# A change to a kernel

A Trainium2 kernel in raw Bass. Each change is traced through the code before it is run; then its result is given, and at the end why.

## The inputs

From the reference program:

~~~python
kernel_name = 'mk_macaron_d2_jaxref_r8_2c658b'
~~~

The reference program's inputs, by name, type and shape:

~~~text
L0_attn_x: float32 [8, 512, 128]
L0_attn_ln_gamma: float32 [128]
L0_attn_ln_beta: float32 [128]
L0_attn_in_proj_w: float32 [128, 512]
L0_attn_conv_w: float32 [256, 4]
L0_attn_conv_b: float32 [256]
L0_attn_x_proj_w: float32 [256, 40]
L0_attn_dt_proj_w: float32 [8, 256]
L0_attn_dt_proj_b: float32 [256]
L0_attn_A_log: float32 [256, 16]
L0_attn_D: float32 [256]
L0_attn_out_proj_w: float32 [256, 128]
L0_attn_glu_w: float32 [128, 256]
L0_attn_glu_b: float32 [256]
L0_ffn_W_gate: float32 [128, 8]
L0_ffn_W1: float32 [8, 128, 512]
L0_ffn_b1: float32 [8, 512]
L0_ffn_W2: float32 [8, 512, 128]
L0_ffn_b2: float32 [8, 128]
L1_attn_Wqkv: float32 [384, 128]
L1_attn_bqkv: float32 [384]
L1_attn_Wout: float32 [128, 128]
L1_attn_bout: float32 [128]
L1_ffn_w1s: float32 [128, 512]
L1_ffn_w2s: float32 [128, 512]
L1_ffn_w3s: float32 [512, 128]
L1_ffn_W1: float32 [8, 128, 512]
L1_ffn_W2: float32 [8, 128, 512]
L1_ffn_W3: float32 [8, 512, 128]
L1_ffn_Wg: float32 [128, 8]
~~~

## The kernel

This version passes the check below. Parts that the changes do not touch are left out, as marked.

~~~python
from contextlib import ExitStack
import numpy as np
import concourse.bass as bass
from concourse import mybir
F32 = mybir.dt.float32
F32R = mybir.dt.float32r
ALU = mybir.AluOpType
ACT = mybir.ActivationFunctionType
AX = mybir.AxisListType
NSEQ, SEQ, D = 8, 512, 128
P = 128
NT = SEQ // P
EPS = 1e-5
E = 8
HID = 512
HC = HID // P
# ... lines 17 to 19 left out
HD = D // HEADS
HG = 4
QB = 32
PAD = WIN // 2
KW = 96
ENGINES = ("pe", "act", "dve", "pool", "sp")
HEADROOM = 1 << 14
class Sems:
    def __init__(self, nc, ctx):
        self.nc, self.ctx = nc, ctx
# ... lines 30 to 40 stand in the diff
    def add(self, engine, name, emit, after=()):
# ... lines 42 to 100 stand in the diff
    for k, s in enumerate(main.steps):
        out.append(s)
        while j < m and (j + 1) * n <= (k + 1) * m:
            out.append(side.steps[j])
            j += 1
    out += side.steps[j:]
    main.steps = out
    return main
def tokens(dram, g):
    return dram[bass.ds(g * SEQ, SEQ), :].rearrange("(k p) d -> p k d", p=P)
def group_of(i, par, ahead=0):
    if i is None:
        return par
    g = i * 2 + (par + ahead)
    if par + ahead >= 2:
        g = (i * 2 + 2) % NSEQ
    return g
def layernorm(st, n, src, dst, T, after, write_after=""):
    stats, mv, sd, rs = T["stats"], T["mv"], T["sd"], T["rs"]
    def bn(eng, i):
        for k in range(NT):
            x = eng.bn_stats(stats[:, k, :], src[:, k, :])
        return x
    def agg(eng, i):
        eng.memset(T["tick"][:], 0.0)
        for k in range(NT):
            x = eng.bn_aggr(mv[:, k, :], stats[:, k, :])
        return x
    def norm(eng, i):
        for k in range(NT):
            x = eng.tensor_scalar(dst[:, k, :], src[:, k, :], mv[:, k, 0:1], rs[:, k:k + 1], ALU.subtract, ALU.mult)
        return x
    st.add("dve", n + ".stats", bn, after)
    st.add("dve", n + ".mv", agg, n + ".stats")
    st.add("act", n + ".sd", lambda eng, i: eng.activation(sd[:], mv[:, :, 1], ACT.Sqrt, bias=T["eps"][:, 0:1]), n + ".mv")
    st.add("dve", n + ".rs", lambda eng, i: eng.reciprocal(rs[:], sd[:]), n + ".sd")
    st.add("dve", n + ".out", norm, n + ".rs " + write_after)
def ln_tiles(sb):
    return dict(stats=sb("stats", [P, NT, 6]), mv=sb("mv", [P, NT, 2]), sd=sb("sd", [P, NT]), rs=sb("rs", [P, NT]), tick=sb("tick", [P, 1]))
def transposes(out, src, ident, n=NT):
    def emit(eng, i):
        for k in range(n):
            x = eng.transpose(out[:, k * P:(k + 1) * P], src[:, k, :], ident[:])
        return x
    return emit
def split_load(st, name, dram, raw, hi, lo, free=""):
# ... lines 147 to 149 left out
def three(eng, out, ahi, alo, bhi, blo, start, stop, skip=False):
    eng.matmul(out, ahi, bhi, start=start, stop=False, skip_group_check=skip)
    eng.matmul(out, ahi, blo, start=False, stop=False, skip_group_check=skip)
    return eng.matmul(out, alo, bhi, start=False, stop=stop, skip_group_check=skip)
def ffn(nc, sems, C, bank, xin, xout, w, gated):
    NE = E + 1 if gated else E
    NU = 2 if gated else 1
    with ExitStack() as ctx:
        def sb(name, shape, dt=F32):
            return ctx.enter_context(nc.sbuf_tensor(name + w["tag"], shape, dt))
        T = ln_tiles(sb)
        T["eps"] = C["eps"]
        up_hi = [sb(f"up_hi{u}", [P, NE, HID], F32R) for u in range(NU)]
        up_lo = [sb(f"up_lo{u}", [P, NE, HID], F32R) for u in range(NU)]
# ... lines 164 to 167 left out
            b1, b1_rows = sb("b1", [P, E, HC]), sb("b1_rows", [E * HC, P])
            b2 = sb("b2", [E, D])
        xp = sb("xp", [P, NT, D])
        xn = sb("xn", [P, NT, D])
        xT_hi = [sb(f"xT_hi{p}", [P, SEQ], F32R) for p in range(2)]
        xT_lo = [sb(f"xT_lo{p}", [P, SEQ], F32R) for p in range(2)]
        lg = sb("lg", [P, NT, E])
# ... lines 175 to 180 left out
        acc = [sb(f"acc{p}", [P, NT, D]) for p in range(2)]
        NR = 2
        gel = [sb(f"gel{r}", [P, SEQ]) for r in range(NR)] if gated else None
        hf = [sb(f"hf{r}", [P, SEQ]) for r in range(NR)]
        h_hi = [sb(f"h_hi{r}", [P, SEQ], F32R) for r in range(NR)]
        h_lo = [sb(f"h_lo{r}", [P, SEQ], F32R) for r in range(NR)]
        HB = bank[0:4]
        YB = bank[4:6]
        TB, GB = bank[6], bank[7]
        st = Steps()
# ... lines 191 to 198 left out
        for e in range(NE):
            r = n % len(raws)
            raw = raws[r][:].rearrange("p (c d) -> p c d", c=HC)
# ... lines 202 to 210 left out
        def prep(st, par, ahead, q):
            n = f"p{q}"
            last = lambda name: "" if ahead == 0 else name
# ... lines 214 to 221 left out
            def gate(eng, i):
                for k in range(NT):
                    t = slice(k * P, (k + 1) * P)
                    x = three(eng, GB[:, k * E:(k + 1) * E], xT_hi[q][:, t], xT_lo[q][:, t], wg_hi[:], wg_lo[:], True, True)
                return x
# ... lines 227 to 235 left out
            if gated:
# ... lines 237 to 242 left out
                st.add("dve", n + ".mk", lambda eng, i: eng.tensor_tensor(mk[q][:, :, 1:E], sel[:, :, 1:E], sel[:, :, 0:E - 1], ALU.subtract), n + ".m0")
            else:
                st.add("dve", n + ".sel", lambda eng, i: eng.tensor_tensor(sel[:], lg[:], top[:, :, 1:2].to_broadcast([P, NT, E]), ALU.is_ge), n + ".top")
                st.add("dve", n + ".sub", lambda eng, i: eng.tensor_tensor(lg[:], lg[:], top[:, :, 0:1].to_broadcast([P, NT, E]), ALU.subtract), n + ".sel")
                st.add("act", n + ".exp", lambda eng, i: eng.activation(ex[:], lg[:], ACT.Exp), n + ".sub")
                st.add("dve", n + ".pick", lambda eng, i: eng.tensor_tensor(ex[:], ex[:], sel[:], ALU.mult), n + ".exp")
                st.add("dve", n + ".sum", lambda eng, i: eng.reduce_sum(den[:], ex[:], AX.X), n + ".pick")
                st.add("dve", n + ".rec", lambda eng, i: eng.reciprocal(den[:], den[:]), n + ".sum")
                st.add("dve", n + ".wsum", lambda eng, i: eng.tensor_tensor(ex[:], ex[:], den[:, :, None].to_broadcast([P, NT, E]), ALU.mult), n + ".rec")
                st.add("dve", n + ".mk", lambda eng, i: eng.tensor_scalar(mk[q][:], ex[:], 0.5 / E, None, ALU.mult), n + ".wsum " + wfree)
        if gated:
            for q in range(2):
                st.add("dve", f"shared{q}", lambda eng, i, q=q: eng.memset(mk[q][:, :, E:E + 1], 0.5))
        pre = Steps()
# ... lines 257 to 263 stand in the diff
            jobs = [(e, c) for e in range(NE) for c in range(HC)]
            pn = f"p{q}.mk" + ("@1" if q == 0 else "")
            px = f"p{q}.xlo" + ("@1" if q == 0 else "")
            main.dma(f"acc{q}.x", lambda eng, i, q=q: eng.dma_start(acc[q][:], tokens(xin, group_of(i, q))), f"out{q}@1")
            if not gated:
                def mT(eng, i, q=q):
                    for k in range(NT):
                        x = eng.transpose(GB[0:E, k * P:(k + 1) * P], mk[q][:, k, :], C["ident"][:])
                    return x
                main.add("pe", f"b{q}.T", mT, pn + (f" b{1 - q}.acc" + ("@1" if q == 0 else "")))
                main.add("act", f"b{q}.mT", lambda eng, i: eng.copy(mkT[:], GB[0:E, :]), f"b{q}.T b{1 - q}.mm" + ("@1" if q == 0 else ""))
                def b2mm(eng, i):
                    for k in range(NT):
                        x = eng.matmul(GB[:, k * P:(k + 1) * P], mkT[:, k * P:(k + 1) * P], b2[:], start=True, stop=True)
# ... lines 278 to 288 left out
            def up(j, q=q):
                e, c = jobs[j]
                def emit(eng, i):
                    for u in range(NU):
                        s = slice(c * P, (c + 1) * P)
                        x = three(eng, HB[(j % nb) * NU + u][:], up_hi[u][:, e, s], up_lo[u][:, e, s], xT_hi[q][:], xT_lo[q][:], True, True)
                    return x
                name = f"h{q}.last" if j == len(jobs) - 1 else f"h{q}.{j}"
                main.add("pe", name, emit, px + " " + rd(j, nb))
                r = j % NR
                hn = name
                if gated:
                    main.add("act", f"g{q}.{j}", lambda eng, i: eng.activation(gel[r][:], HB[(j % nb) * NU][:], ACT.Gelu), hn + " " + nm("f", j, NR))
                    main.add("dve", f"f{q}.{j}", lambda eng, i: eng.tensor_tensor(hf[r][:], gel[r][:], HB[(j % nb) * NU + 1][:], ALU.mult), f"g{q}.{j} " + nm("l", j, NR))
                    main.add("act", f"i{q}.{j}", lambda eng, i: eng.copy(h_hi[r][:], hf[r][:]), f"f{q}.{j} " + nm("y", j, NR))
                else:
                    b = b1[:, e, c:c + 1]
                    main.add("act", f"f{q}.{j}", lambda eng, i: eng.activation(hf[r][:], HB[j % nb][:], ACT.Relu, bias=b), hn + " " + nm("l", j, NR))
                    main.add("act", f"i{q}.{j}", lambda eng, i: eng.activation(h_hi[r][:], HB[j % nb][:], ACT.Relu, bias=b), nm("y", j, NR))
                main.add("dve", f"l{q}.{j}", lambda eng, i: eng.tensor_tensor(h_lo[r][:], hf[r][:], h_hi[r][:].bitcast(F32), ALU.subtract), f"i{q}.{j} f{q}.{j} " + nm("y", j, NR))
            def rd(j, nb):
                return nm("f" if gated else "i", j, nb)
            def down(j, q=q):
                e, c = jobs[j]
                r = j % NR
                Y = YB[e % 2]
                def emit(eng, i):
                    for k in range(NT):
                        t = slice(k * P, (k + 1) * P)
                        x = three(eng, Y[:, t], h_hi[r][:, t], h_lo[r][:, t], dn_hi[:, e, c, :], dn_lo[:, e, c, :],
                                  c == 0 and k == 0, c == HC - 1 and k == NT - 1, skip=True)
                    return x
                free = ""
                if c == 0:
                    ee = e - 2
                    if ee >= 0:
                        free = f"a{q}.{ee}"
                    else:
                        ee = NE + ee
                        if NE % 2:
                            ee = NE - 1 if e % 2 == 0 else NE - 2
                        free = (f"acc{1 - q}.last" if ee == NE - 1 else f"a{1 - q}.{ee}") + ("@1" if q == 0 else "")
                main.add("pe", f"y{q}.{j}", emit, f"l{q}.{j} i{q}.{j} " + free)
                if c == HC - 1:
                    def accum(eng, i):
                        for k in range(NT):
                            x = eng.scalar_tensor_tensor(acc[q][:, k, :], Y[:, k * P:(k + 1) * P], mk[q][:, k, e:e + 1], acc[q][:, k, :], ALU.mult, ALU.add)
                        return x
                    prev = (f"acc{q}.x" + ("" if gated else f" b{q}.acc")) if e == 0 else f"a{q}.{e - 1}"
                    main.add("dve", f"acc{q}.last" if e == NE - 1 else f"a{q}.{e}", accum, f"y{q}.{j} {pn} " + prev)
            LEAD = 2
            for j in range(len(jobs) + LEAD):
                if j < len(jobs):
                    up(j)
                if j >= LEAD:
                    down(j - LEAD)
            main.dma(f"out{q}", lambda eng, i, q=q: eng.dma_start(tokens(xout, group_of(i, q)), acc[q][:]), f"acc{q}.last")
            prep(side, q, 1, 1 - q)
            cut = len(main.steps) * 3 // 4
            head, tail = Steps(), main.steps[cut:]
# ... lines 349 to 355 stand in the diff
    st.add("pool", "c.id0", lambda eng, i: eng.memset(C["ident"][:], 0.0))
    st.add("pool", "c.id", lambda eng, i: eng.affine_select(out=C["ident"][:], in_=C["ident"][:], compare_op=ALU.not_equal, fill=1.0,
                                                          base=0, pattern=[[-1, P]], channel_multiplier=1), "c.id0")
    st.add("pool", "c.one", lambda eng, i: eng.memset(C["one"][:], 1.0))
    st.add("pool", "c.eps", lambda eng, i: eng.memset(C["eps"][:], EPS))
    def powers(eng, i):
        for e in range(E):
# ... lines 363 to 369 stand in the diff
                gate=a["L0_ffn_W_gate"], b1=a["L0_ffn_b1"].rearrange("e (c p) -> (e c) p", p=P), b2=a["L0_ffn_b2"])
def ffn1_weights(a):
    def pick(shared, routed):
        return lambda e: a[routed][e] if e < E else a[shared]
    return dict(tag="_f1", up=[pick("L1_ffn_w1s", "L1_ffn_W1"), pick("L1_ffn_w2s", "L1_ffn_W2")],
                down=lambda e: pick("L1_ffn_w3s", "L1_ffn_W3")(e).rearrange("(c p) d -> p c d", p=P), gate=a["L1_ffn_Wg"])
def mamba(nc, sems, C, bank, xin, xout, a):
    with ExitStack() as ctx:
        def sb(name, shape, dt=F32):
            return ctx.enter_context(nc.sbuf_tensor(name + "_m", shape, dt))
        def two(name, shape, dt=F32):
            return [sb(name + str(p), shape, dt) for p in range(2)]
        T = ln_tiles(sb)
# ... lines 383 to 392 left out
        rows = sb("rows", [64, P])
# ... lines 394 to 400 left out
        xp = sb("xp", [P, NT, D])
        xn = sb("xn", [P, NT, D])
        xm = sb("xm", [P, NT, D])
        skip = two("skip", [P, NT, D])
        hT = sb("hT", [P, SEQ])
# ... lines 406 to 424 left out
        SB, SC, SY, SX = bank[0:2], bank[2:4], bank[4:6], bank[6:8]
        GAM, BET, CB, DV, DB, = 0, 1, 2, 4, 6
        st = Steps()
        row = lambda ap: ap.rearrange("(h p) -> h p", p=P)
# ... lines 429 to 438 left out
        for k, (w, at, o0) in enumerate([(w_b, 0, RANK), (w_b, 32, RANK), (w_c, 0, RANK + NST), (w_c, 32, RANK + NST)]):
# ... lines 440 to 459 left out
                    x = eng.tensor_scalar(diag[:, h, k, :], C["ident"][:], conv_w[:, h, k:k + 1], None, ALU.mult)
            return x
        st.add("dve", "diag", taps, "mw7")
        def prep(st, par, ahead, q):
            n = f"p{q}"
            last = lambda name: "" if ahead == 0 else name
# ... lines 466 to 476 left out
            for c in range(2 * NH):
                nm = f"{n}.in{c}"
                X = SX[(c + 1) % 2]
                before = f"{n}.h" if c < 2 else f"{n}.e{c - 2}"
# ... lines 481 to 488 left out
            for h in range(NH):
                X = SX[(h + 1) % 2]
# ... lines 491 to 497 left out
            def proj(X, w, m):
                def emit(eng, i):
                    for h in range(NH):
                        x = eng.matmul(X[0:m, :], w[:, h, :], u[q][:, h, :], start=h == 0, stop=h == NH - 1)
                    return x
# ... lines 503 to 505 left out
            for k, (w, dst) in enumerate(((w_b, bp), (w_c, cp))):
                X = SX[(k + 1) % 2]
# ... lines 508 to 511 left out
            for h in range(NH):
                X = SX[(h + 1) % 2]
                bias = cols[:, DB + h:DB + h + 1]
                st.add("pe", f"{n}.dt{h}", lambda eng, i, h=h, X=X: eng.matmul(X[:], w_dt2[:, h * P:(h + 1) * P], dtr[:], start=True, stop=True),
                       f"{n}.dtr.s {n}.spl0 {n}.spl1")
                vold = f" {n}.sp{h - 1}" if h else last(f" {prev}.sp1{back}")
                st.add("act", f"{n}.v{h}", lambda eng, i, X=X, bias=bias: eng.activation(v[:], X[:], ACT.Identity, bias=bias), f"{n}.dt{h}" + vold)
                st.add("act", f"{n}.a{h}", lambda eng, i: eng.activation(ab[:], v[:], ACT.Abs), f"{n}.v{h}")
                st.add("act", f"{n}.x{h}", lambda eng, i: eng.activation(ab[:], ab[:], ACT.Exp, scale=-1.0), f"{n}.a{h}")
                st.add("act", f"{n}.l{h}", lambda eng, i: eng.activation(ab[:], ab[:], ACT.Ln, bias=C["one"][:, 0:1]), f"{n}.x{h}")
                st.add("dve", f"{n}.sp{h}", lambda eng, i, h=h: eng.scalar_tensor_tensor(dt[q][:, h, :], v[:], 0.0, ab[:], ALU.max, ALU.add), f"{n}.l{h} " + free)
                st.add("dve", f"{n}.du{h}", lambda eng, i, h=h: eng.tensor_tensor(du[q][:, h, :], dt[q][:, h, :], u[q][:, h, :], ALU.mult), f"{n}.sp{h}")
        T["actick"] = sb("actick", [P, 1])
        pre = Steps()
        prep(pre, 0, 0, 0)
# ... lines 527 to 533 stand in the diff
            ready = f"p{q}.du1 p{q}.spl1 p{q}.spl0" if q else "p0.du1@1 p0.spl1@1 p0.spl0@1"
            jobs = [(n, h) for n in range(NST) for h in range(NH)]
            NJ = len(jobs)
            def nm(kind, j, dj, total):
                k = j - dj
                return f"{kind}{q}.{k}" if k >= 0 else f"{kind}{1 - q}.{k + total}" + ("@1" if q == 0 else "")
            def bcast(n, q=q):
                def emit(eng, i):
                    eng.matmul(SB[n % 2][:], sel[:, n, :], bp[q][:], start=True, stop=True)
                    return eng.matmul(SC[n % 2][:], sel[:, n, :], cp[q][:], start=True, stop=True)
                main.add("pe", f"bc{q}.{n}", emit, ready + " " + nm("ph", 2 * n + 1, 4, NJ))
# ... lines 545 to 586 left out
            for k2 in range(2):
                G = SC[k2][:].rearrange("p (k c) -> p k c", k=2)
                main.add("act", f"sg{q}.{k2}", (lambda G, k2: lambda eng, i: eng.activation(sg[:, 2 * k2:2 * k2 + 2, :], G[:, :, D:2 * D], ACT.Sigmoid))(G, k2),
                         f"gl{q} go{1 - q}.1{other}")
                main.add("dve", f"go{q}.{k2}", (lambda G, k2, q: lambda eng, i: eng.tensor_tensor(o[q][:, 2 * k2:2 * k2 + 2, :], G[:, :, 0:D], sg[:, 2 * k2:2 * k2 + 2, :], ALU.mult))(G, k2, q),
                         f"sg{q}.{k2} st{q}@1")
            main.add("dve", f"fin{q}", (lambda q: lambda eng, i: eng.tensor_tensor(o[q][:], o[q][:], skip[q][:], ALU.add))(q), f"go{q}.0 go{q}.1")
            main.dma(f"st{q}", (lambda q: lambda eng, i: eng.dma_start(tokens(xout, group_of(i, q)), o[q][:]))(q), f"fin{q}")
            prep(side, q, 1, 1 - q)
            cut = len(main.steps) * 3 // 4
            head = Steps()
            head.steps = main.steps[4:cut]
# ... lines 599 to 605 stand in the diff
    BB = 4
    HB = NB // 2
    VW = HG * HD + 1
    with ExitStack() as ctx:
        def sb(name, shape, dt=F32):
            return ctx.enter_context(nc.sbuf_tensor(name + "_a", shape, dt))
        T = ln_tiles(sb)
        T["eps"] = C["eps"]
        w_q, w_k = sb("w_q", [P, HG, P]), sb("w_k", [P, HG, P])
        w_v, w_o = sb("w_v", [P, D]), sb("w_o", [P, D])
        b_rows, b_cols = sb("b_rows", [2 * HG, P]), sb("b_cols", [P, 2 * HG])
        b_v, b_o = sb("b_v", [1, D]), sb("b_o", [1, D])
        ones, valid = sb("ones", [1, P]), sb("valid", [1, KP])
        band = sb("band", [P, KW])
        own = sb("own", [P, HG * HD])
        fold = sb("fold", [P, QB])
        xp, xn = sb("xp", [P, NT, D]), sb("xn", [P, NT, D])
        xT = sb("xT", [P, KP])
        two = lambda name, shape: [sb(name + str(p), shape) for p in range(2)]
# ... lines 625 to 628 left out
        mx = two("mx", [P, NB])
# ... lines 630 to 634 left out
        BS, BT, BO, BZ, BX = bank[0:2], bank[2:4], bank[4], bank[5], bank[6:8]
        st = Steps()
# ... lines 637 to 657 left out
        def quadrants(name, emit, after):
            for r in range(HG):
                last = r == HG - 1
                st.add("pool", name if last else f"{name}.{r}", lambda eng, i, r=r: emit(eng, r, slice(32 * r, 32 * r + 32)), after if r == 0 else f"{name}.{r - 1}")
        quadrants("m3", lambda eng, r, p: eng.affine_select(out=band[p, :], in_=band[p, :], compare_op=ALU.is_ge, fill=-1e30, base=0,
                                                          pattern=[[1, KW]], channel_multiplier=-1), "m2")
        quadrants("m4", lambda eng, r, p: eng.affine_select(out=band[p, :], in_=band[p, :], compare_op=ALU.is_ge, fill=-1e30, base=WIN - 1,
                                                          pattern=[[-1, KW]], channel_multiplier=1), "m3")
        quadrants("m5", lambda eng, r, p: eng.memset(own[p, HD * r:HD * r + HD], 1.0), "m4")
        quadrants("m6", lambda eng, r, p: eng.affine_select(out=fold[p, :], in_=fold[p, :], compare_op=ALU.not_equal, fill=1.0, base=0,
                                                          pattern=[[-1, QB]], channel_multiplier=1), "m5")
# ... lines 669 to 684 left out
        def prep(st, par, ahead, q):
            n = f"p{q}"
            last = lambda name: "" if ahead == 0 else name
# ... lines 688 to 697 left out
            for k, (w, g) in enumerate(units):
                X = BX[k % 2]
                W = (w_q, w_k)[w]
# ... lines 701 to 714 left out
            for k in range(NB // 4):
                X = BX[k % 2]
                def vals(eng, i, X=X, k=k):
                    for j in range(4):
                        b = 4 * k + j
                        keys = slice(b * QB, b * QB + KW)
                        eng.matmul(X[0:KW, j * D:(j + 1) * D], xT[:, keys], w_v[:], start=True, stop=False)
                        x = eng.matmul(X[0:KW, j * D:(j + 1) * D], valid[:, keys], b_v[:], start=False, stop=True)
                    return x
                st.add("pe", f"{n}.vm{k}", vals, readers[k % 2])
                st.add("act", f"{n}.v{k}", lambda eng, i, X=X, k=k: eng.copy(vb[q][:, 4 * k:4 * k + 4, :, 0:VW - 1], X[0:KW, :].rearrange("p (b g c) -> p b g c", b=4, g=HG)),
                       f"{n}.vm{k} " + vfree)
                readers[k % 2] = f"{n}.v{k}"
        pre = Steps()
# ... lines 729 to 735 stand in the diff
            main, side = Steps(), Steps()
            w1 = "" if q else "@1"
            ready = f"p{q}.e6{w1} p{q}.e7{w1}"
            main.dma(f"ox{q}", (lambda q: lambda eng, i: eng.dma_start(o[q][:], tokens(xin, group_of(i, q))))(q), f"st{q}@1")
            def before(g, kind):
                return f"{kind.format(q=q, g=g - 1)}" if g else f"{kind.format(q=1 - q, g=HG - 1)}{w1}"
            def before2(g, kind):
                return kind.format(q=q, g=g - 2) if g >= 2 else kind.format(q=1 - q, g=HG + g - 2) + w1
            def scores(g, q=q):
                S, M = s[g % 2], mx[g % 2]
                for c in range(NB // BB):
                    X = BS[c % 2]
                    def mm(eng, i, X=X, c=c):
# ... lines 749 to 761 left out
            def outputs(g, q=q):
                S = s[g % 2]
                for c in range(NB // BB):
                    k = g * (NB // BB) + c
                    X, W = BT[c % 2], pT[k % 3]
# ... lines 767 to 773 left out
                    old = f"pv{q}.{kk // 4}.{kk % 4}" if kk >= 0 else f"pv{1 - q}.{(kk + 16) // 4}.{(kk + 16) % 4}{w1}"
                    main.add("act", f"pe{q}.{g}.{c}", lambda eng, i, X=X, W=W: eng.copy(W[:].rearrange("p b q -> p (b q)"), X[0:KW, :]), f"pt{q}.{g}.{c} {old}")
                    h = c // 2
                    def pv(eng, i, W=W, c=c):
                        for j in range(BB):
                            b = c * BB + j
                            at = (b % HB) * VW
# ... lines 781 to 804 left out
            main.add("act", f"oc{q}", lambda eng, i: eng.copy(oT[:], BZ[:]), f"ot{q}.{HG - 1}.1 op{1 - q}{w1}")
            def proj(eng, i):
                for k in range(NT):
                    t = slice(k * P, (k + 1) * P)
                    eng.matmul(BT[0][:, t], oT[:, t], w_o[:], start=True, stop=False)
                    x = eng.matmul(BT[0][:, t], ones[:], b_o[:], start=False, stop=True)
                return x
            main.add("pe", f"op{q}", proj, f"oc{q} pe{q}.{HG - 1}.2")
            main.add("dve", f"op{q}.r", (lambda q: lambda eng, i: eng.tensor_tensor(o[q][:], o[q][:], BT[0][:].rearrange("p (k d) -> p k d", d=D), ALU.add))(q), f"op{q} ox{q}")
# ... lines 814 to 820 stand in the diff
         "L1_attn_Wqkv", "L1_attn_bqkv", "L1_attn_Wout", "L1_attn_bout", "L1_ffn_w1s", "L1_ffn_w2s", "L1_ffn_w3s",
         "L1_ffn_W1", "L1_ffn_W2", "L1_ffn_W3", "L1_ffn_Wg"]
TRANSPOSED = ("L1_attn_Wqkv", "L1_attn_Wout")
def program(nc, a, out):
    with ExitStack() as ctx:
        sems = Sems(nc, ctx)
# ... lines 827 to 839 stand in the diff
    nc = bacc.Bacc("TRN2", target_bir_lowering=False, num_devices=1)
    arrays, a = {}, {}
    for name in NAMES:
        v = np.asarray(inputs[name])
        if name == "L0_attn_x":
            v = v.reshape(NSEQ * SEQ, D)
        if name in TRANSPOSED:
            v = v.T
        v = np.ascontiguousarray(v)
        arrays["in_" + name] = v
        a[name] = nc.dram_tensor("in_" + name, v.shape, mybir.dt.from_np(v.dtype), kind="ExternalInput").ap()
    out = nc.dram_tensor("out_0", [NSEQ * SEQ, D], F32, kind="ExternalOutput").ap()
# ... lines 852 to 854 left out
~~~

## The check

Each version is built for the chip and then run in the instruction-level simulator with its race detector on. The run must end, and the outputs must be finite and agree with the reference within bounds. A version can fail by a data race, a semaphore race, a deadlock, NaN or inf, wrong values, a read of memory that it has not written, or a refusal by the build. The simulator fills memory that was never written with NaN and refuses most reads of bytes that still belong to an earlier tile.

## Change 1, to the kernel above

~~~diff
--- before.py
+++ after.py
@@ -30,11 +30,9 @@
         self.sem = {e: ctx.enter_context(nc.semaphore("done_" + e)) for e in ENGINES}
         self.at = {e: HEADROOM for e in ENGINES}
         self.started = False
-    def dma(self, name):
-        if name not in self.sem:
-            self.sem[name] = self.ctx.enter_context(self.nc.semaphore("dma_" + name))
-            self.at[name] = HEADROOM
-        return self.sem[name]
+    def dma(self, name, start):
+        self.sem[name] = self.ctx.enter_context(self.nc.semaphore("dma_" + name))
+        self.at[name] = start
 class Steps:
     def __init__(self):
         self.steps = []
@@ -42,59 +40,78 @@
         self.steps.append((engine, name, emit, after.split() if isinstance(after, str) else list(after), False))
     def dma(self, name, emit, after="", engine="sp"):
         self.steps.append((engine, name, emit, after.split(), True))
-    def run(self, nc, sems, count=None):
-        place, per, new = {}, {e: 0 for e in ENGINES}, []
-        for engine, name, _, _, is_dma in self.steps:
+def run(nc, sems, before=None, loop=None, count=0, after=None):
+    parts = [(p, n) for p, n in ((before, 1), (loop, count), (after, 1)) if p is not None]
+    place, new, at = {}, [], dict(sems.at)
+    per_part = []
+    for part, n in parts:
+        per, base = {}, {}
+        looped = part is loop
+        for engine, name, _, _, is_dma in part.steps:
             assert name not in place, name
             if is_dma:
                 if name not in sems.sem:
-                    sems.dma(name)
-                    new.append(name)
-                place[name], per[name] = (name, 16), 16
+                    sems.dma(name, 0 if engine == "pool" else HEADROOM)
+                    at[name] = sems.at[name]
+                    if engine != "pool":
+                        new.append(name)
+                s, k = name, 16
+                per[s] = 16
             else:
-                per[engine] += 1
-                place[name] = (engine, per[engine])
-        new_engines, sems.started = not sems.started, True
-        base = dict(sems.at)
-        def emit_all(engine, eng, i):
-            waited = {}
-            for who, name, emit, after, is_dma in self.steps:
-                if who != engine:
+                s = engine
+                k = per[s] = per.get(s, 0) + 1
+            base.setdefault(s, at[s])
+            place[name] = (s, k, looped, base)
+        for s in per:
+            at[s] += per[s] * n
+        per_part.append(per)
+    new_engines, sems.started = not sems.started, True
+    def emit_all(part, n, per, engine, eng, i):
+        waited = {}
+        for who, name, emit, after_, is_dma in part.steps:
+            if who != engine:
+                continue
+            for a in after_:
+                what, _, lag = a.partition("@")
+                s, k, looped, base = place[what]
+                inside = looped and part is loop
+                if inside:
+                    rel = k - int(lag or 0) * per[s]
+                else:
+                    rel = k + (per_part[parts.index((loop, count))][s] * (count - 1) if looped else 0)
+                key = (s, inside)
+                if waited.get(key, -HEADROOM) >= rel:
                     continue
-                for a in after:
-                    what, _, lag = a.partition("@")
-                    s, k = place[what]
-                    rel = k - int(lag or 0) * per[s]
-                    if waited.get(s, -HEADROOM) >= rel:
-                        continue
-                    waited[s] = rel
-                    eng.wait_ge(sems.sem[s], base[s] + rel if i is None else i * per[s] + (base[s] + rel))
-                emit(eng, i).then_inc(sems.sem[name if is_dma else engine], 16 if is_dma else 1)
-        def stream(engine):
-            def body(eng):
-                if new_engines:
-                    eng.sem_inc(sems.sem[engine], HEADROOM)
-                if engine == "sp":
-                    for n in new:
-                        eng.sem_inc(sems.sem[n], HEADROOM)
-                if count is None:
-                    emit_all(engine, eng, None)
-                elif any(s[0] == engine for s in self.steps):
+                waited[key] = rel
+                value = base[s] + rel
+                eng.wait_ge(sems.sem[s], i * per[s] + value if inside else value)
+            emit(eng, i).then_inc(sems.sem[name if is_dma else engine], 16 if is_dma else 1)
+    def stream(engine):
+        def body(eng):
+            if new_engines:
+                eng.sem_inc(sems.sem[engine], HEADROOM)
+            if engine == "sp":
+                for n in new:
+                    eng.sem_inc(sems.sem[n], HEADROOM)
+            for (part, n), per in zip(parts, per_part):
+                if part is not loop:
+                    emit_all(part, n, per, engine, eng, None)
+                elif any(s[0] == engine for s in part.steps):
                     with eng.Fori(0, count) as i:
-                        emit_all(engine, eng, i)
-                if engine == "sp":
-                    for s in self.steps:
+                        emit_all(part, n, per, engine, eng, i)
+            if engine == "sp":
+                for part, _ in parts:
+                    for s in part.steps:
                         if s[4]:
-                            eng.wait_ge(sems.sem[s[1]], base[s[1]] + 16 * (count or 1))
-            return body
-        with nc.Block() as block:
-            block.sync(stream("sp"))
-            block.gpsimd(stream("pool"))
-            block.scalar(stream("act"))
-            block.vector(stream("dve"))
-            block.tensor(stream("pe"))
-        for s, n in per.items():
-            sems.at[s] = base[s] + n * (count or 1)
+                            eng.wait_ge(sems.sem[s[1]], at[s[1]])
+        return body
+    with nc.Block() as block:
+        block.sync(stream("sp"))
+        block.gpsimd(stream("pool"))
+        block.scalar(stream("act"))
+        block.vector(stream("dve"))
+        block.tensor(stream("pe"))
+    sems.at.update(at)
 def merge(main, side):
     out, n, m = [], len(main.steps), len(side.steps)
     j = 0
@@ -257,7 +274,7 @@
         prep(pre, 0, 0, 0)
         pre.steps = [(a, b, c, d + ((["wg.lo"] + ([] if gated else ["b1"])) if b == "p0.gate" else []), f) for a, b, c, d, f in pre.steps]
         st.steps += pre.steps
-        st.run(nc, sems)
+        run(nc, sems, before=st)
         loop = Steps()
         for q in range(2):
             main, side = Steps(), Steps()
@@ -349,7 +366,7 @@
             k0 = 12
             head.steps = main.steps[k0:cut]
             loop.steps += main.steps[:k0] + merge(head, side).steps + tail
-        loop.run(nc, sems, count=NSEQ // 2)
+        run(nc, sems, loop=loop, count=NSEQ // 2)
 def consts(nc, sems, sb):
     C = dict(ident=sb("ident", [P, P]), eps=sb("eps", [P, 1]), one=sb("one", [P, 1]), pow2=sb("pow2", [P, E]))
     st = Steps()
@@ -363,7 +380,7 @@
             x = eng.memset(C["pow2"][:, e:e + 1], float(1 << (E - 1 - e)))
         return x
     st.add("pool", "c.pow2", powers)
-    st.run(nc, sems)
+    run(nc, sems, before=st)
     return C
 def ffn0_weights(a):
     return dict(tag="_f0", up=[lambda e: a["L0_ffn_W1"][e]], down=lambda e: a["L0_ffn_W2"][e].rearrange("(c p) d -> p c d", p=P),
@@ -527,7 +544,7 @@
         needs = {"p0.h": ["cols"], "p0.in0": ["mw0"], "p0.u0": ["cols"], "p0.e0": ["z3"], "p0.conv0": ["diag"], "p0.dtr": ["mw1"],
                  "p0.bc0": ["mx0", "mx1", "mx2", "mx3"], "p0.dt0": ["mw2"], "p0.T": ["cols"], "p0.v0": ["cols"]}
         st.steps += [(e, nm, f, list(af) + needs.get(nm, []), d) for e, nm, f, af, d in pre.steps]
-        st.run(nc, sems)
+        run(nc, sems, before=st)
         loop = Steps()
         for q in range(2):
             main, side = Steps(), Steps()
@@ -599,7 +616,7 @@
             loop.steps += main.steps[:4] + merge(head, side).steps + main.steps[cut:]
         fix = {"bc0.0": ["fin1@1", "gT1@1"], "bc1.0": ["fin0", "gT0"], "bc0.1": ["fin1@1"], "bc1.1": ["fin0"]}
         loop.steps = [(e, nm, f, list(af) + fix.get(nm, []), d) for e, nm, f, af, d in loop.steps]
-        loop.run(nc, sems, count=NSEQ // 2)
+        run(nc, sems, loop=loop, count=NSEQ // 2)
 def attention(nc, sems, C, bank, xin, xout, a):
     NB = SEQ // QB
     KP = SEQ + 2 * PAD
@@ -729,7 +746,7 @@
         prep(pre, 0, 0, 0)
         needs = {"p0.m0": ["mx0", "mx1", "m8"], "p0.e0": ["b_cols", "mq"], "p0.e1": ["b_cols", "m9"], "p0.vm0": ["mw0", "mw2", "v1", "m8"], "p0.v0": ["m9"]}
         st.steps += [(e, nm, f, list(af) + needs.get(nm, []), d) for e, nm, f, af, d in pre.steps]
-        st.run(nc, sems)
+        run(nc, sems, before=st)
         loop = Steps()
         scale = float(1.0 / np.sqrt(np.float32(HD)))
         for q in range(2):
@@ -814,7 +831,210 @@
             main.dma(f"st{q}", (lambda q: lambda eng, i: eng.dma_start(tokens(xout, group_of(i, q)), o[q][:]))(q), f"op{q}.r")
             prep(side, q, 1, 1 - q)
             loop.steps += merge(main, side).steps
-        loop.run(nc, sems, count=NSEQ // 2)
+        run(nc, sems, loop=loop, count=NSEQ // 2)
+RT = NSEQ * NT + E
+XS_SHARED, XS_ROUTED = 1, NSEQ * NT + 2
+XS_TILES = XS_ROUTED + RT + 1
+TILES = NSEQ * NT
+def clear_rows(nc, sems, xs):
+    with ExitStack() as ctx:
+        zero = ctx.enter_context(nc.sbuf_tensor("zero", [P, 5, D], F32))
+        st = Steps()
+        st.add("pool", "c.zero", lambda eng, i: eng.memset(zero[:], 0.0))
+        for k in range(XS_TILES // 5):
+            st.dma(f"w{k}", (lambda k: lambda eng, i: eng.dma_start(xs[k * 5 * P:(k + 1) * 5 * P, :].rearrange("(k p) d -> p k d", p=P), zero[:]))(k), "c.zero")
+        assert XS_TILES % 5 == 0
+        run(nc, sems, before=st)
+def ffn1(nc, sems, C, bank, xin, xout, w, xs, ys):
+    NU = 2
+    with ExitStack() as ctx:
+        def sb(name, shape, dt=F32):
+            return ctx.enter_context(nc.sbuf_tensor(name + w["tag"], shape, dt))
+        U32, I32 = mybir.dt.uint32, mybir.dt.int32
+        two = lambda name, shape, dt=F32: [sb(name + str(p), shape, dt) for p in range(2)]
+        T = ln_tiles(sb)
+        T["eps"] = C["eps"]
+        up_hi = [sb(f"up_hi{u}", [P, E + 1, HID], F32R) for u in range(NU)]
+        up_lo = [sb(f"up_lo{u}", [P, E + 1, HID], F32R) for u in range(NU)]
+        dn = sb("dn", [P, E + 1, HC, D])
+        wg = sb("wg", [P, E])
+        raw = [sb(f"raw{r}", [P, HID]) for r in range(3)]
+        xp, xn, xT = two("xp", [P, NT, D]), two("xn", [P, NT, D]), sb("xT", [P, SEQ])
+        xn_all = sb("xn_all", [P, TILES, D])
+        lg = sb("lg", [P, TILES, E])
+        mx, ge, wt, v1 = sb("mx", [P, TILES]), sb("ge", [P, TILES, E]), sb("wt", [P, TILES, E]), sb("v1", [P, TILES])
+        oh, ohr = sb("oh", [P, TILES, E]), sb("ohr", [P, TILES * E], F32R)
+        tri, one_r = sb("tri", [P, P], F32R), sb("one_r", [P, P], F32R)
+        tri_f, one_f = sb("tri_f", [P, P]), sb("one_f", [P, E * TILES])
+        tot, cum, exc = sb("tot", [P, E, TILES]), sb("cum", [P, E, TILES]), sb("exc", [P, E, TILES])
+        cnt, ntl, tcum, base = sb("cnt", [P, E]), sb("ntl", [P, E]), sb("tcum", [P, E]), sb("base", [P, E])
+        steps128 = sb("steps128", [P, TILES])
+        tile_no = sb("tile_no", [1, RT + 4])
+        many = sb("many", [P, E, TILES])
+        slot_f, slot = sb("slot_f", [P, TILES]), sb("slot", [P, TILES], U32)
+        te_f, te_c, te = sb("te_f", [1, RT + 4]), sb("te_c", [1, RT + 4, E - 1]), sb("te", [1, RT + 4], I32)
+        xg = two("xg", [P, D])
+        x_hi, x_lo = two("x_hi", [P, P], F32R), two("x_lo", [P, P], F32R)
+        gel, hf, hT, yb = two("gel", [P, HID]), two("hf", [P, HID]), two("hT", [P, HID]), two("yb", [P, D])
+        HB, HT, XB, YB = bank[0:4], bank[4:6], bank[6], bank[7]
+        st, loop = Steps(), Steps()
+        st.dma("wg", lambda eng, i: eng.dma_start(wg[:], w["gate"]))
+        last, n = ["", "", ""], 0
+        for u in range(NU):
+            for e in range(E + 1):
+                r = n % 3
+                hi, lo = up_hi[u][:, e, :], up_lo[u][:, e, :]
+                st.dma(f"w{n}", (lambda r, u, e: lambda eng, i: eng.dma_start(raw[r][:], w["up"][u](e)))(r, u, e), last[r], engine="pool" if False else "act_q" if False else "sp")
+                st.add("pool", f"w{n}.hi", (lambda r, hi: lambda eng, i: eng.tensor_copy(hi, raw[r][:]))(r, hi), f"w{n}")
+                st.add("pool", f"w{n}.lo", (lambda r, hi, lo: lambda eng, i: eng.tensor_tensor(lo, raw[r][:], hi.bitcast(F32), ALU.subtract))(r, hi, lo), f"w{n}.hi")
+                last[r] = f"w{n}.lo"
+                n += 1
+        weights = st
+        st = Steps()
+        st.dma("wg", lambda eng, i: eng.dma_start(wg[:], w["gate"]))
+        for q in range(2):
+            w1 = "" if q else "@1"
+            loop.dma(f"x{q}", (lambda q: lambda eng, i: eng.dma_start(xp[q][:], tokens(xin, group_of(i, q))))(q), f"ln{q}.out@1")
+            layernorm(loop, f"ln{q}", xp[q], xn[q], T, f"x{q}", f"T{q}@1 xs{q}@1 keep{q}@1")
+            loop.dma(f"xs{q}", (lambda q: lambda eng, i: eng.dma_start(tokens(xs[XS_SHARED * P:, :], group_of(i, q)), xn[q][:]))(q), f"ln{q}.out")
+            loop.add("act", f"keep{q}", (lambda q: lambda eng, i: eng.copy(xn_all[:, bass.ds((i * 2 + q) * NT, NT), :], xn[q][:]))(q), f"ln{q}.out")
+            loop.add("pe", f"T{q}", transposes(HB[q], xn[q], C["ident"]), f"ln{q}.out xc{q}@1")
+            loop.add("act", f"xc{q}", (lambda q: lambda eng, i: eng.copy(xT[:], HB[q][:]))(q), f"T{q} gt{1 - q}{w1}")
+            def gate(eng, i, q=q):
+                for k in range(NT):
+                    x = eng.matmul(HT[q][:, k * E:(k + 1) * E], xT[:, k * P:(k + 1) * P], wg[:], start=True, stop=True)
+                return x
+            loop.add("pe", f"gt{q}", gate, f"xc{q} lg{q}@1 wg")
+            loop.add("dve", f"lg{q}", (lambda q: lambda eng, i: eng.tensor_copy(lg[:, bass.ds((i * 2 + q) * NT, NT), :], HT[q][:, 0:NT * E].rearrange("p (k e) -> p k e", e=E)))(q), f"gt{q}")
+        rt = Steps()
+        every = lambda ap, n: ap[:, :, None].to_broadcast([P, TILES, n])
+        pow2 = C["pow2"][:, None, :].to_broadcast([P, TILES, E])
+        chain = [""]
+        def dve(name, emit, extra=""):
+            rt.add("dve", name, emit, f"{chain[0]} {extra}")
+            chain[0] = name
+        tt = lambda out, a, b, op: (lambda eng, i: eng.tensor_tensor(out, a, b, op))
+        dve("r.max", lambda eng, i: eng.reduce_max(mx[:], lg[:], AX.X), "lg0 lg1")
+        dve("r.ge", tt(ge[:], lg[:], every(mx, E), ALU.is_ge))
+        dve("r.wt", tt(wt[:], ge[:], pow2, ALU.mult))
+        dve("r.v1", lambda eng, i: eng.reduce_sum(v1[:], wt[:], AX.X))
+        dve("r.st", tt(wt[:], every(v1, E), pow2, ALU.is_ge))
+        dve("r.o0", lambda eng, i: eng.tensor_copy(oh[:, :, 0:1], wt[:, :, 0:1]))
+        dve("r.oh", tt(oh[:, :, 1:E], wt[:, :, 1:E], wt[:, :, 0:E - 1], ALU.subtract))
+        dve("r.ohr", lambda eng, i: eng.tensor_copy(ohr[:], oh[:].rearrange("p t e -> p (t e)")))
+        rt.add("pe", "r.rank", lambda eng, i: eng.matmul(XB[:, 0:TILES * E], tri[:], ohr[:], start=True, stop=True), "r.ohr t.tri")
+        rt.add("pe", "r.tot", lambda eng, i: eng.matmul(YB[:, 0:TILES * E], one_r[:], ohr[:], start=True, stop=True), "r.ohr t.one")
+        dve("r.t", lambda eng, i: eng.tensor_copy(tot[:], YB[:, 0:TILES * E].rearrange("p (t e) -> p e t", e=E)), "r.tot")
+        flat = lambda t: t[:].rearrange("p e t -> p (e t)")
+        dve("r.cum", lambda eng, i: eng.tensor_tensor_scan(flat(cum), one_f[:], flat(tot), 0.0, ALU.mult, ALU.add), "t.onef")
+        dve("r.exc", tt(exc[:], cum[:], tot[:], ALU.subtract))
+        dve("r.cnt", tt(cnt[:], cum[:, :, TILES - 1], exc[:, :, 0], ALU.subtract))
+        dve("r.many", tt(many[:], cnt[:, :, None].to_broadcast([P, E, TILES]), steps128[:, None, :].to_broadcast([P, E, TILES]), ALU.is_gt), "t.s128")
+        dve("r.ntl", lambda eng, i: eng.reduce_sum(ntl[:], many[:], AX.X))
+        dve("r.tc", lambda eng, i: eng.tensor_tensor_scan(tcum[:], one_f[:, 0:E], ntl[:], 0.0, ALU.mult, ALU.add))
+        dve("r.b0", tt(base[:], tcum[:], ntl[:], ALU.subtract))
+        dve("r.b1", lambda eng, i: eng.tensor_scalar(base[:], base[:], float(P), float(XS_ROUTED * P), ALU.mult, ALU.add))
+        dve("r.b2", tt(base[:], base[:], exc[:, :, 0], ALU.subtract))
+        dve("r.pos", tt(exc[:], exc[:], base[:, :, None].to_broadcast([P, E, TILES]), ALU.add))
+        dve("r.row", tt(wt[:], XB[:, 0:TILES * E].rearrange("p (t e) -> p t e", e=E), exc[:].rearrange("p e t -> p t e"), ALU.add), "r.rank")
+        dve("r.own", tt(wt[:], wt[:], oh[:], ALU.mult))
+        dve("r.sum", lambda eng, i: eng.reduce_sum(slot_f[:], wt[:], AX.X))
+        dve("r.slot", lambda eng, i: eng.tensor_copy(slot[:], slot_f[:]))
+        dve("r.te", tt(te_c[:], tile_no[:, :, None].to_broadcast([1, RT + 4, E - 1]), tcum[0:1, None, 0:E - 1].to_broadcast([1, RT + 4, E - 1]), ALU.is_ge), "t.no")
+        dve("r.tf", lambda eng, i: eng.reduce_sum(te_f[:], te_c[:], AX.X))
+        dve("r.ti", lambda eng, i: eng.tensor_copy(te[:], te_f[:]))
+        tb = Steps()
+        tb.add("pool", "t.0", lambda eng, i: eng.memset(tri_f[:], 1.0))
+        tb.add("pool", "t.1", lambda eng, i: eng.affine_select(out=tri_f[:], in_=tri_f[:], compare_op=ALU.is_gt, fill=0.0, base=0, pattern=[[1, P]], channel_multiplier=-1), "t.0")
+        tb.add("pool", "t.tri", lambda eng, i: eng.tensor_copy(tri[:], tri_f[:]), "t.1")
+        tb.add("pool", "t.onef", lambda eng, i: eng.memset(one_f[:], 1.0))
+        tb.add("pool", "t.one", lambda eng, i: eng.tensor_copy(one_r[:], one_f[:, 0:P]), "t.onef")
+        tb.add("pool", "t.s128", lambda eng, i: eng.iota(steps128[:], [[P, TILES]], base=0, channel_multiplier=0, allow_small_or_imprecise_dtypes=True), "t.one")
+        tb.add("pool", "t.no", lambda eng, i: eng.iota(tile_no[:], [[1, RT + 4]], base=0, channel_multiplier=0, allow_small_or_imprecise_dtypes=True), "t.s128")
+        tb.steps += st.steps
+        wl = Steps()
+        wl.steps = [s for s in weights.steps if s[1] != "wg"]
+        for c in range(E + 1):
+            wl.dma(f"wd{c}", (lambda c: lambda eng, i: eng.dma_start(dn[:, c, :, :], w["down"](c)))(c))
+        wl.steps += rt.steps
+        run(nc, sems, before=tb, loop=loop, count=NSEQ // 2, after=wl)
+        def tile_loop(region, tiles, expert, alongside):
+            pre, loop = Steps(), Steps()
+            row = lambda t: bass.ds(t * P, P) if not isinstance(t, int) else slice(t * P, t * P + P)
+            for t in range(2):
+                pre.dma(f"x.{t}", (lambda t: lambda eng, i: eng.dma_start(xg[t][:], xs[row(region + t), :]))(t))
+            pre.add("pe", "T.", lambda eng, i: eng.transpose(XB[:, 0:P], xg[0][:], C["ident"][:]), "x.0")
+            pre.add("act", "xh.", lambda eng, i: eng.copy(x_hi[0][:], XB[:, 0:P]), "T.")
+            pre.add("dve", "xl.", lambda eng, i: eng.tensor_tensor(x_lo[0][:], XB[:, 0:P], x_hi[0][:].bitcast(F32), ALU.subtract), "xh.")
+            pre.add("dve", "f.", lambda eng, i: eng.memset(hf[1][:], 0.0))
+            for q in range(2):
+                o = 1 - q
+                w1 = "" if q else "@1"
+                j = lambda i, d: i * 2 + (q + d)
+                def load(eng, i, q=q):
+                    return eng.dma_start(xg[q][:], xs[bass.ds(((i * 2 + (q + 2)) % tiles) * P + region * P, P), :])
+                loop.dma(f"ld{q}", load, f"T{o}{w1} T.")
+                def up(eng, i, q=q):
+                    if expert is None:
+                        r = eng.value_load(te[0:1, bass.ds(i * 2 + q, 1)], min_val=0, max_val=E - 1)
+                        W = lambda t: t[:, bass.ds(r, 1), :].rearrange("p a n -> p (a n)")
+                    else:
+                        W = lambda t: t[:, expert, :]
+                    for u in range(NU):
+                        x = three(eng, HB[2 * q + u][:], x_hi[q][:], x_lo[q][:], W(up_hi[u]), W(up_lo[u]), True, True)
+                    return x
+                loop.add("pe", f"up{q}", up, f"xl{o}{w1} xl. f{q}@1")
+                loop.add("act", f"g{q}", (lambda q: lambda eng, i: eng.activation(gel[q][:], HB[2 * q][:], ACT.Gelu))(q), f"up{q} f{q}@1")
+                loop.add("dve", f"f{q}", (lambda q: lambda eng, i: eng.tensor_tensor(hf[q][:], gel[q][:], HB[2 * q + 1][:], ALU.mult))(q), f"g{q} ht{o}{w1}")
+                def ht(eng, i, o=o):
+                    for c in range(HC):
+                        x = eng.transpose(HT[o][:, c * P:(c + 1) * P], hf[o][:, c * P:(c + 1) * P], C["ident"][:])
+                    return x
+                loop.add("pe", f"ht{q}", ht, f"f{o}{w1} f. hc{q}@1")
+                loop.add("act", f"hc{q}", (lambda o: lambda eng, i: eng.copy(hT[o][:], HT[o][:]))(o), f"ht{q} dn{q}@1")
+                loop.add("pe", f"T{q}", (lambda o: lambda eng, i: eng.transpose(XB[:, 0:P], xg[o][:], C["ident"][:]))(o), f"ld{o}{w1} x.1 xl{o}{w1}")
+                loop.add("act", f"xh{q}", (lambda o: lambda eng, i: eng.copy(x_hi[o][:], XB[:, 0:P]))(o), f"T{q} up{o}{w1}")
+                loop.add("dve", f"xl{q}", (lambda o: lambda eng, i: eng.tensor_tensor(x_lo[o][:], XB[:, 0:P], x_hi[o][:].bitcast(F32), ALU.subtract))(o), f"xh{q}")
+                def down(eng, i, q=q, o=o):
+                    if expert is None:
+                        r = eng.value_load(te_prev[0:1, bass.ds(i * 2 + q, 1)], min_val=0, max_val=E - 1)
+                        W = lambda c: dn[:, bass.ds(r, 1), c, :].rearrange("p a n -> p (a n)")
+                    else:
+                        W = lambda c: dn[:, expert, c, :]
+                    for c in range(HC):
+                        x = eng.matmul(YB[:, 0:D], hT[o][:, c * P:(c + 1) * P], W(c), start=c == 0, stop=c == HC - 1)
+                    return x
+                loop.add("pe", f"dn{q}", down, f"hc{q} yc{o}{w1}")
+                loop.add("dve", f"yc{q}", (lambda o: lambda eng, i: eng.tensor_copy(yb[o][:], YB[:, 0:D]))(o), f"dn{q} st{q}@1")
+                loop.dma(f"st{q}", (lambda q, o: lambda eng, i: eng.dma_start(ys[bass.ds(i * 2 * P + (q - 1 + region) * P, P), :], yb[o][:]))(q, o), f"yc{q}")
+            pre.steps += alongside.steps
+            run(nc, sems, before=pre, loop=loop, count=tiles // 2 + 1)
+        te_prev = sb("te_prev", [1, RT + 4], I32)
+        sc = Steps()
+        for t in range(TILES):
+            sc.dma(f"sc{t % 8}.{t}" if False else f"sc{t}", (lambda t: lambda eng, i: eng.indirect_dma_start(
+                xs[:, :], bass.IndirectOffsetOnAxis(slot[:, t:t + 1], 0), xn_all[:, t, :], None))(t), engine="pool")
+        sc.add("dve", "te.0", lambda eng, i: eng.memset(te_prev[:, 0:1], 0))
+        sc.add("dve", "te.1", lambda eng, i: eng.tensor_copy(te_prev[:, 1:RT + 4], te[:, 0:RT + 3]), "te.0")
+        tile_loop(XS_SHARED, TILES, E, sc)
+        tile_loop(XS_ROUTED, RT, None, Steps())
+        fin = Steps()
+        acc, sh = xp, xn
+        for g in range(NSEQ):
+            q = g % 2
+            for k in range(NT):
+                t = g * NT + k
+                fin.dma(f"sc{t}", (lambda t: lambda eng, i: eng.indirect_dma_start(
+                    xn_all[:, t, :], None, ys[:, :], bass.IndirectOffsetOnAxis(slot[:, t:t + 1], 0)))(t), engine="pool")
+            old = f"fo{g - 2}" if g >= 2 else ""
+            fin.dma(f"fx{g}", (lambda g, q: lambda eng, i: eng.dma_start(acc[q][:], tokens(xin, g)))(g, q), old)
+            fin.dma(f"fs{g}", (lambda g, q: lambda eng, i: eng.dma_start(sh[q][:], tokens(ys[XS_SHARED * P:, :], g)))(g, q), f"fb{g - 2}" if g >= 2 else "")
+            fin.add("dve", f"fa{g}", (lambda g, q: lambda eng, i: eng.scalar_tensor_tensor(acc[q][:], sh[q][:], 0.5, acc[q][:], ALU.mult, ALU.add))(g, q), f"fx{g} fs{g}")
+            rows = xn_all[:, g * NT:(g + 1) * NT, :]
+            fin.add("dve", f"fb{g}", (lambda rows, q: lambda eng, i: eng.scalar_tensor_tensor(acc[q][:], rows, 0.5, acc[q][:], ALU.mult, ALU.add))(rows, q),
+                    f"fa{g} " + " ".join(f"sc{g * NT + k}" for k in range(NT)))
+            fin.dma(f"fo{g}", (lambda g, q: lambda eng, i: eng.dma_start(tokens(xout, g), acc[q][:]))(g, q), f"fb{g}")
+        run(nc, sems, before=fin)
 NAMES = ["L0_attn_x", "L0_attn_ln_gamma", "L0_attn_ln_beta", "L0_attn_in_proj_w", "L0_attn_conv_w", "L0_attn_conv_b",
          "L0_attn_x_proj_w", "L0_attn_dt_proj_w", "L0_attn_dt_proj_b", "L0_attn_A_log", "L0_attn_D", "L0_attn_out_proj_w",
          "L0_attn_glu_w", "L0_attn_glu_b", "L0_ffn_W_gate", "L0_ffn_W1", "L0_ffn_b1", "L0_ffn_W2", "L0_ffn_b2",
@@ -827,13 +1047,16 @@
         C = consts(nc, sems, lambda name, shape, dt=F32: ctx.enter_context(nc.sbuf_tensor(name, shape, dt)))
         bank = [ctx.enter_context(nc.psum_tensor(f"bank{b}", [P, SEQ], F32)) for b in range(8)]
         x = [a["L0_attn_x"]] + [nc.dram_tensor(f"x{k}", [NSEQ * SEQ, D], F32, kind="Internal").ap() for k in range(1, 6)] + [out]
+        xs = nc.dram_tensor("xs", [XS_TILES * P, D], F32, kind="Internal").ap()
+        ys = nc.dram_tensor("ys", [XS_TILES * P, D], F32, kind="Internal").ap()
+        clear_rows(nc, sems, xs)
         f0, f1 = ffn0_weights(a), ffn1_weights(a)
         ffn(nc, sems, C, bank, x[0], x[1], f0, gated=False)
         mamba(nc, sems, C, bank, x[1], x[2], a)
         ffn(nc, sems, C, bank, x[2], x[3], f0 | {"tag": "_f0b"}, gated=False)
-        ffn(nc, sems, C, bank, x[3], x[4], f1, gated=True)
+        ffn1(nc, sems, C, bank, x[3], x[4], f1, xs, ys)
         attention(nc, sems, C, bank, x[4], x[5], a)
-        ffn(nc, sems, C, bank, x[5], x[6], f1 | {"tag": "_f1b"}, gated=True)
+        ffn1(nc, sems, C, bank, x[5], x[6], f1 | {"tag": "_f1b"}, xs, ys)
 def kernel(**inputs):
     import concourse.bacc as bacc
     from concourse.bass_utils import run_bass_kernel_spmd
~~~

### Trace

1. Hunks in order.
- `Sems.dma` takes a start value.
- `Steps.run` becomes `run(before, loop, count, after)`: up to three parts in one Block. It touches every wait value and the `waited` filter.
- The ffn, consts, mamba and attention calls are renamed.
- `clear_rows` zeroes `xs`.
- `ffn1` is new. It routes tokens to slots, scatters into `xs`, runs tiles by expert into `ys`, and gathers back. It uses all eight banks, about twenty new DMA semaphore families and many SBUF buffers.
- `program` adds `xs` and `ys`, and calls `ffn1` twice.

2. Start values. SP-issued semaphores start at 16384 through SP's `sem_inc`. Pool-issued ones start at 0, and no `sem_inc` is made because `new` excludes them. `sc0` reaches 16 after the scatter and 32 after the gather, and `sems.at.update(at)` carries that value. The final SP waits use `at[s[1]]`, the total over all parts. These agree with the increments.

3. Wait values in a loop. For a step inside the loop, the value is `i * per[s] + base[s] + k - lag * per[s]`, as before. For a step of the loop seen from `after`, `rel = k + per * (count - 1)` with the loop's base. With count 4, the last increment of `lg1` is computed correctly.

4. Does the `waited` filter still hold across parts? The key is `(s, inside)`, and the stored number is `rel`, not `base[s] + rel`. Two waits from the `after` part, one on a loop step and one on an `after` step, share the key `(s, False)` while their bases differ. The call `run(nc, sems, before=tb, loop=loop, count=NSEQ // 2, after=wl)` has both kinds.

5. Count DVE steps in that loop. Each q has `ln.stats`, `ln.mv`, `ln.rs`, `ln.out` and `lg`: five, so `per["dve"]` is 10. `lg0` is k=5 and `lg1` is k=10. `tb` has no DVE step, so with B as the DVE count at entry, the loop base is B and the `after` base is B+40.

6. Run DVE's `after` stream. `r.max` has `"lg0 lg1"`: `rel` is 5+30=35, a wait for B+35; then 10+30=40, a wait for B+40. Now `waited[("dve", False)] = 40`. `r.ge` depends on `r.max`, which is k=1 with base B+40. It needs B+41, but `waited.get(key, -HEADROOM) >= rel` reads 40 >= 1, so `continue`. The wait is dropped.

7. How far does it reach? `r.wt` wants k=2, `r.v1` k=3, and so on. The chain ends at `r.ti`, and has fewer than 40 DVE steps (28 by the listing), so every `chain[0]` wait on DVE is suppressed. Waits on PE (`r.tot`, `r.rank`) and pool (`t.onef`, `t.s128`, `t.no`) have other keys and survive. PE's own wait on `r.ohr` has its own `waited` dictionary, and gets B+48 correctly.

8. Is anything else ordering the pair? `r.max` writes `mx`, and the very next DVE instruction `r.ge` reads it through `every(mx, E)`. No semaphore wait or instruction stands between them. The Trainium skill (VectorE, the DRAIN section) states that a same-engine read-after-write on DVE is not made safe by the DRAIN, and was measured stale without a semaphore. The same holds for `ge` into `r.wt`, `wt` into `r.v1`, and `v1` into `r.st`. These are unordered accesses to the same SBUF bytes on every schedule.

9. Other parts with the same key. In `tile_loop` the loop waits on `T.`, `x.1`, `xl.` and `f.`, all in the one `before` part with one base. `T.` is PE, `x.1` is a DMA, `xl.` k=1 and `f.` k=2 are DVE, so no mixing occurs. `fin` and `clear_rows` are single parts. The first loop's `wg` is a DMA semaphore with one use. Pool in `wl` waits on no loop step. Only the routing chain is hit.

10. Tile loop buffers. `ld0` fills `xg[0]` with tile 2i+2 after `T1@1`; `T1` then turns it into `x_hi[0]`, which `up0` reads in the next trip after `xl1@1`. In trip 0 the `pre` steps supply it. `hf[1]` is filled by `f.` before `ht0` reads it. `XB` is rewritten by `T{q}` only after `xl{o}`, which is after `xh{o}`. `YB` is rewritten after `yc{o}`. No bank has two engines at once here.

11. Indices. `RT` is 40, `XS_ROUTED` 34 and `XS_TILES` 75, divisible by 5. The routed loop has 21 trips: last i=20, q=1 stores tile 40+34=74, inside the array. Trip 0, q=0 stores tile 33, unused space. The shared loop's last store is also tile 33, in an earlier run whose stores are awaited. `te` index reaches 41 of 44, with values at most 7. `te_prev[0]` is set to 0.

12. Unwritten bytes. `xs` is zeroed throughout, so padding rows are finite. Gathers read only `ys` rows of assigned slots, in tiles the loop writes. `fx` waits `fo{g-2}`, and `fs` waits `fb{g-2}`.

13. Space. The four up arrays take 73,728 bytes, `dn` 18,432 and `xn_all` 16,384; with the rest the total is near 155 KiB of about 208. It closes.

14. Scatter beside the shared loop. The `sc` DMAs write routed rows of `xs` from row 34*128 up, while SP reads shared rows below 33*128. By address they are disjoint; whether the detector takes the whole `xs[:, :]` is not shown. Slots are distinct since rank plus base is unique.

15. Weighing. The dropped same-engine waits of steps 6 to 8 are certain from the printed `waited` code, and come in the first run of the first `ffn1`. Nothing earlier in the program shows a fault. The simulator may well compute right values in order, but its race detector should report DVE's write of `mx` against its read in `r.ge`. The forecast is a data race in SBUF; the remaining doubt is whether the detector orders neighbouring DVE instructions by itself.

Verdict before the run: it fails with a data race (chance of passing: 10 in 100).

### Result

The version failed with a data race.

~~~text
RaceCondition: Single-core race (core 0)
READ(mx_f1) without proper synchronization with prior op WRITE(mx_f1) which is DVE instruction #2860, but this READ is only synchronized with DVE instructions through #2859.
Prior Instruction I-9161 : DVE TensorReduce wait:S[done_dve]>=18340 out=[dt.float32@mx_f1_set:[[32, 128], [1, 32]]] in=[dt.float32@lg_f1_set:[[256, 128], [8, 32], [1, 8]]] op=AluOpType.max axis=AxisListType.X  update:S[done_dve]++1
Current Instruction I-9162 : DVE TensorTensor out=[dt.float32@ge_f1_set:[[256, 128], [1, 256]]] in=[dt.float32@lg_f1_set:[[256, 128], [1, 256]], dt.float32@mx_f1_set:[[32, 128], [1, 32], [0, 8]]] op=AluOpType.is_ge  update:S[done_dve]++1
~~~

## Trying a fix

Steps 4 to 8 found it. The message's 18340 is B+40 for `lg1`, so B is 18300; `r.ge` needs 18341 for `mx_f1`, but 40 >= 1 drops that wait. The filter must compare counts that include `base[s]`.

~~~diff
--- before.py
+++ after.py
@@ -81,8 +81,8 @@
                     rel = k + (per_part[parts.index((loop, count))][s] * (count - 1) if looped else 0)
                 key = (s, inside)
-                if waited.get(key, -HEADROOM) >= rel:
+                value = base[s] + rel
+                if waited.get(key, -HEADROOM) >= value:
                     continue
-                waited[key] = rel
-                value = base[s] + rel
+                waited[key] = value
                 eng.wait_ge(sems.sem[s], i * per[s] + value if inside else value)
             emit(eng, i).then_inc(sems.sem[name if is_dma else engine], 16 if is_dma else 1)
~~~

With full counts, `r.ge` waits for 18341 and each later step of the routing chain for its own predecessor. Waits inside a loop share one base, so their filter is unchanged; no buffer or semaphore is added. The main remaining risk is later code the first run may not have reached: the scatters into `xs[:, :]` run beside one another and beside the shared loop's loads, and the detector may count them as whole-tensor writes. Chance of passing: 68 in 100.

The patched version passed the check.

The run confirms the order: the dropped waits are back, and no second fault shows. The scatters into `xs[:, :]`, the forecast's main risk, are not reported by the simulator; the patched version was not run on a chip. The patch cures the fault: each restored wait is one that the step list asks for. The printed code shows no other place to mend.

## Why change 1 failed

A skip of an already satisfied wait is sound when it compares counts of one semaphore, either absolute or as offsets from one base. The old `Steps.run` compared `rel` too, but had one base per semaphore per call, so offsets ranked as counts do. The Trainium skill's VectorE page gives the order rule: it measured stale data on trn2 in back-to-back DVE writes and reads with no semaphore between them, so a chip would be exposed; this kernel on one is not run.

The trace in hindsight. Steps 4 to 6 decided it, and the result confirms them.

Step 1's "about twenty new DMA semaphore families" is too many: the printed `ffn1` names twelve at most (`wg`, `w`, `x`, `xs`, `wd`, `x.`, `ld`, `st`, `sc`, `fx`, `fs`, `fo`).

Step 7 has two false statements. "28 by the listing": the `dve(...)` calls from `r.max` to `r.ti` number 26, still under 40. It also says the waits on PE "(`r.tot`, `r.rank`)" survive: DVE's wait on `r.tot` has rel 2, so the later one on `r.rank`, rel 1 on the same base, is skipped, harmlessly because the first covers it.

The doubt in step 15, whether the detector orders neighbouring DVE instructions by itself, is settled: it does not. The pass of the patched version settles the doubt of step 14 for the simulator: the scatter into `xs[:, :]` beside the shared loop is not reported.

To carry over. When separately counted parts are joined in one instruction stream, check that a filter which skips already satisfied waits compares absolute semaphore values or offsets from one base, not offsets from differing bases. Test the first wait on a new part's step after a wait on the loop's last step.
